# A change to a kernel

A Trainium2 kernel in raw Bass. Each change is traced through the code before it is run; then its result is given, and at the end why.

## The inputs

From the reference program:

~~~python
kernel_name = 'mk_macaron_d1_jaxref_r8_1d2403'
_drawn_inputs = setup_inputs
def setup_inputs(seed: int=0):
    np.random.seed(seed)
    _w = jnp.asarray
    def _L0_attn_setup():
        import jax, jax.numpy as jnp
        import numpy as np
        FP32_EPS = 1.1920929e-07
        def rms_norm(x):
            return x * jax.lax.rsqrt(jnp.mean(x * x, axis=-1, keepdims=True) + FP32_EPS)
        key = jax.random.key(seed)
        k1, k2, k3, k4 = jax.random.split(key, 4)
        n_embd, n_qkv = (128, 128)
        B, T = (4, 1024)
        def casted_init(k, out_f, in_f):
            s = 3.0 ** 0.5 * in_f ** (-0.5)
            return jax.random.uniform(k, (out_f, in_f), jnp.float32, -s, s)
        return {'x': jax.random.normal(k1, (B, T, n_embd), jnp.float32), 'w_qkv': casted_init(k2, 3 * n_qkv, n_embd), 'w_swiglu': casted_init(k3, 2 * n_embd, n_qkv), 'w_out': casted_init(k4, n_embd, n_embd)}
    _L0_attn_in = _L0_attn_setup()
    def _L0_ffn_setup():
        import jax, jax.numpy as jnp
        import numpy as np
        B, S, D, F, E, NS, K = (2, 128, 128, 512, 8, 8, 2)
        FS = F // NS
        key = jax.random.key(seed)
        ks = jax.random.split(key, 8)
        scale = 0.02
        return {'hidden_states': jax.random.normal(ks[0], (B, S, D), jnp.float32), 'gate_W': jax.random.normal(ks[1], (E, D), jnp.float32) * scale, 'w1_e': jax.random.normal(ks[2], (E, D, F), jnp.float32) * scale, 'w3_e': jax.random.normal(ks[3], (E, D, F), jnp.float32) * scale, 'w2_e': jax.random.normal(ks[4], (E, F, D), jnp.float32) * scale, 'w1_s': jax.random.normal(ks[5], (NS, D, FS), jnp.float32) * scale, 'w3_s': jax.random.normal(ks[6], (NS, D, FS), jnp.float32) * scale, 'w2_s': jax.random.normal(ks[7], (NS, FS, D), jnp.float32) * scale}
    _L0_ffn_in = _L0_ffn_setup()
    _d = {'L0_attn_x': _L0_attn_in['x'], 'L0_attn_w_qkv': _L0_attn_in['w_qkv'], 'L0_attn_w_swiglu': _L0_attn_in['w_swiglu'], 'L0_attn_w_out': _L0_attn_in['w_out'], 'L0_ffn_gate_W': _L0_ffn_in['gate_W'], 'L0_ffn_w1_e': _L0_ffn_in['w1_e'], 'L0_ffn_w3_e': _L0_ffn_in['w3_e'], 'L0_ffn_w2_e': _L0_ffn_in['w2_e'], 'L0_ffn_w1_s': _L0_ffn_in['w1_s'], 'L0_ffn_w3_s': _L0_ffn_in['w3_s'], 'L0_ffn_w2_s': _L0_ffn_in['w2_s']}
    _x0 = _d['L0_attn_x']
    _d['L0_attn_x'] = jax.random.normal(jax.random.fold_in(jax.random.key(seed), 1), (16, 256, 128), dtype=_x0.dtype)
    del _x0
    return _d
def setup_inputs(seed=0):
    import zlib
    import numpy as np
    out = dict(_drawn_inputs(seed))
    spreads = {}
    factors = {'L0_attn_w_qkv': 5.879,
     'L0_attn_w_swiglu': 5.195,
     'L0_attn_w_out': 5.105,
     'L0_ffn_gate_W': 8.0,
     'L0_ffn_w1_e': 8.0,
     'L0_ffn_w3_e': 8.0,
     'L0_ffn_w2_e': 8.0,
     'L0_ffn_w1_s': 8.0,
     'L0_ffn_w3_s': 8.0,
     'L0_ffn_w2_s': 8.0}
    for name, (base, spread) in spreads.items():
        noise = np.random.default_rng([zlib.crc32(name.encode()), seed]).standard_normal(out[name].shape)
        drawn = base * np.exp(spread * noise) if base else spread * noise
        out[name] = jnp.asarray(drawn.astype(out[name].dtype))
    for name, factor in factors.items():
        out[name] = (out[name] * factor).astype(out[name].dtype)
    return out
~~~

## The kernel

This version passes the check below. Parts that the changes do not touch are left out, as marked.

~~~python
import concourse.bass as bass
from concourse import mybir
from contextlib import ExitStack
P = 128
D = 128
NT = 4096
TILES = NT // P
E = 8
TOPK = 2
F = 512
FT = F // P
CH = 4
CHUNKS = TILES // CH
# ... lines 14 to 26 stand in the diff
ROW = D + TOPK
LN_EPS = 1e-5
# ... lines 29 to 31 left out
WCOLS = 1024
WPARTS = E * F // WCOLS
# ... lines 34 to 41 left out
FRONT = [7, 6]
# ... lines 43 to 54 left out
LN_STEPS = {}
# ... lines 56 to 58 left out
POOL_END = BATCHES + max(lag for _, lag in POOL_STAGES)
POOL_AHEAD = sum(len(chunks) for k, chunks in LN_STEPS.items() if k < POOL_END)
LN_AHEAD = sum(len(chunks) for chunks in LN_STEPS.values())
TURNED_STEP = {20: (0, 1), 21: (2,), 22: (3,), 23: (4,), 24: (5,)}
# ... lines 63 to 68 left out
i32 = mybir.dt.int32
ALU = mybir.AluOpType
ACT = mybir.ActivationFunctionType
X_AXIS = mybir.AxisListType.X
class Step:
    def __init__(self, r, u, unroll, first):
        self.r, self.u, self.unroll, self.first = r, u, unroll, first
        self.i = r * unroll + u
    @classmethod
    def of(cls, i, unroll):
        return cls(i // unroll, i % unroll, unroll, i)
    def past(self, n):
        return self.first >= n or not isinstance(self.r, int)
    def over(self, n):
        return self.r * (self.unroll // n) + self.u // n
def pipelined(eng, stages, count, unroll, guard=2, at=None, straight=False):
    deepest = max(d for _, d in stages)
    head = count if straight else -(-(deepest + guard) // unroll) * unroll
    def static(k):
        if at and k in at:
            at[k]()
        for stage, d in stages:
            i = k - d
            if 0 <= i < count:
                stage(Step.of(i, unroll))
    for k in range(min(head, count)):
        static(k)
    if count > head:
        with eng.Fori(0, (count - head) // unroll) as r:
            for u in range(unroll):
                for stage, d in stages:
                    k = head + u - d
                    stage(Step(r + k // unroll, k % unroll, unroll, k))
    for k in range(count, count + deepest):
        static(k)
class Chain:
    def __init__(self, eng, sem):
        self.eng, self.sem, self.n = eng, sem, 0
    def then(self, instruction):
        instruction.then_inc(self.sem, 1)
        self.n += 1
        self.eng.wait_ge(self.sem, self.n)
def macaron(nc, x, w_qkvT, w_swigluT, w_outT, gateT, w1_e, w3_e, w2_e, w1_s, w3_s, w2_s, out):
    ctx = ExitStack()
    with ctx:
        def sb(name, shape, dt=fp32):
            return ctx.enter_context(nc.sbuf_tensor(name, shape, dt))
        def ps(name, shape, dt=fp32):
            return ctx.enter_context(nc.psum_tensor(name, shape, dt))
        def sem(name):
            return ctx.enter_context(nc.semaphore(name))
        tokens = nc.dram_tensor("tokens", [NT, ROW], fp32, kind="Internal").ap()
# ... lines 121 to 130 left out
        X = sb("X", [P, TILES, D])
        W13H = sb("W13H", [P, 2, E * F], fp32r)
        memory = overlaid([("W13", [P, 2, E * F], fp32)], [("YF", [P, TOPK, TILES, D], fp32)],
                          [("W13L", [P, 2, E * F], fp32r)])
        W13, W13L, YF = memory["W13"], memory["W13L"], memory["YF"]
        W2 = sb("W2", [P, E * FT * D])
        W13SH = sb("W13SH", [P, 2, F], fp32r)
        memory = overlaid([("W13S", [P, 2, F], fp32)], [("W13SL", [P, 2, F], fp32r)])
# ... lines 139 to 144 left out
        ident = sb("ident", [P, P])
        ones = sb("ones", [P, P])
        upto = sb("upto", [P, P])
        before = sb("before", [P, P], bf16)
# ... lines 149 to 155 stand in the diff
        minus_half = sb("minus_half", [P, 3 * TB])
        rms_eps = sb("rms_eps", [P, 2, TB])
# ... lines 158 to 161 left out
        row_a = sb("row_a", [P, TILES])
        row_b = sb("row_b", [P, TILES])
# ... lines 164 to 176 stand in the diff
        pos_part = sb("pos_part", [P, 2, TOPK * TILES])
        is_choice = sb("is_choice", [P, TOPK, TILES_R])
        gate_parts = sb("gate_parts", [P, 2, GT, TOPK])
        gate = sb("gate", [P, 2, GT])
        found = sb("found", [P, TILES_R])
        source = sb("source", [P, TILES_R], i32)
        target = sb("target", [P, TILES_R], i32)
        at_stats = sb("at_stats", [P, 2, TB, 6])
# ... lines 185 to 191 left out
        qk_ss = sb("qk_ss", [P, 2, 2, TB])
        memory = overlaid(
# ... lines 194 to 200 stand in the diff
        prob = memory["prob"]
        cand = memory["cand"]
        onehot = [memory[f"onehot{k}"] for k in range(TOPK)]
# ... lines 204 to 216 stand in the diff
        memory = overlaid(
            [("Y", [P, 4, TOPK, TB, D], fp32), ("XNT", [P, NT], fp32)],
            [("hs", [P, 2, FT, CH * P], fp32),
             ("at_place", [P, DEEP, BATCH, P], bf16),
             ("in_tile", [P, DEEP, BATCH, TILES_R], bf16),
# ... lines 222 to 226 left out
        silu = memory["silu"]
# ... lines 228 to 230 left out
        memory = overlaid(
            [("xn", [P, 2, TB, D], fp32),
# ... lines 233 to 239 left out
             ("ya", [P, 2, TB, D], fp32),
             ("yT", [P, 2, TB * P], fp32),
# ... lines 242 to 248 stand in the diff
        sq = memory["sq"]
        wkv = memory["wkv"]
# ... lines 251 to 257 left out
        ag = memory["ag"]
        ha = memory["ha"]
# ... lines 260 to 265 stand in the diff
        psT = ps("psT", [P, 512])
        psY = ps("psY", [P, 512])
        x_in = [sem(f"x_in{c}") for c in range(CHUNKS)]
        small_in = sem("small_in")
        experts_in = sem("experts_in")
# ... lines 271 to 278 stand in the diff
        ln_stat = sem("ln_stat")
        ln_scaled = sem("ln_scaled")
# ... lines 281 to 294 left out
        w_off_done = sem("w_off_done")
# ... lines 296 to 302 left out
        g_full = sem("g_full")
        u_full = sem("u_full")
        silu_done = sem("silu_done")
        h_done = sem("h_done")
        sh_full = sem("sh_full")
        sh_added = sem("sh_added")
        rows_in = [sem(f"rows_in{p}") for p in range(RING)]
        xT_psum = sem("xT_psum")
        xT_done = sem("xT_done")
        xT_link = sem("xT_link")
# ... lines 313 to 320 stand in the diff
        y_sent = [sem(f"y_sent{p}") for p in range(2)]
        y_in = [sem(f"y_in{p}") for p in range(4)]
# ... lines 323 to 359 left out
        last_y = [psY, psT]
        block = ctx.enter_context(nc.Block())
        CONSTS = 13
        SHARED = CHUNKS * FT
        front = [chunks * FT for chunks in FRONT]
        def shared_at(l, k):
# ... lines 366 to 374 stand in the diff
            return 16 * (GT * whole - (GT - LAST) * short)
        def wait_apart(eng, semaphore, value):
            if isinstance(value, int):
# ... lines 378 to 388 left out
        def _(sp):
# ... lines 390 to 399 left out
            for l in range(2):
# ... lines 401 to 406 left out
                for p in range(2):
                    sp.wait_ge(y_sent[p], sent(l, p, GROUPS // 2))
# ... lines 409 to 433 left out
        def _(pool):
            one = Chain(pool, const_link)
            pool.memset(ones[:, :], 1.0).then_inc(consts, 1)
# ... lines 437 to 445 left out
            pool.affine_select(out=ident[:, :], in_=ident[:, :], compare_op=ALU.not_equal, fill=1.0,
                               base=0, pattern=[[-1, P]], channel_multiplier=1).then_inc(consts, 1)
            pool.affine_select(out=upto[:, :], in_=upto[:, :], compare_op=ALU.is_ge, fill=0.0,
                               base=0, pattern=[[1, P]], channel_multiplier=-1).then_inc(consts, 1)
            pool.affine_select(out=before[:, :], in_=before[:, :], compare_op=ALU.is_gt, fill=0.0,
                               base=0, pattern=[[1, P]], channel_multiplier=-1).then_inc(consts, 1)
            pool.iota(own_row[:, :], pattern=[[P, TILES_R]], base=TOPK * NT + 1, channel_multiplier=1,
                      allow_small_or_imprecise_dtypes=True).then_inc(consts, 1)
            pool.iota(column[:, :], pattern=[[1, P]], base=0, channel_multiplier=0,
                      allow_small_or_imprecise_dtypes=True).then_inc(consts, 1)
            pool.iota(partition[:, :], pattern=[[0, 1]], base=0, channel_multiplier=1,
# ... lines 457 to 463 stand in the diff
                pool.wait_ge(ln_stat, s.i + (l * CHUNKS + 1))
                pool.tensor_tensor(ln_rstd[:, s.u, :], ln_var[:, s.u, :], minus_half[:, 0:CH], ALU.pow)\
                    .then_inc(ln_scaled, 1)
            def add_routed(s):
                xs = X[:, bass.ds(s.i * TB, TB), :]
                pool.wait_ge(y_in[s.u % 4], 16 * TOPK * (s.over(4) + 1))
                if s.first == 0:
                    pool.wait_ge(sh_added, FRONT[0])
                if s.first == FRONT[0] * CH // TB:
                    pool.wait_ge(sh_added, CHUNKS)
                pool.tensor_tensor(xs, xs, Y[:, s.u % 4, 0, :, :], ALU.add).then_inc(add_link, 1)
                wait_apart(pool, add_link, s.i + 1)
                pool.tensor_tensor(xs, xs, Y[:, s.u % 4, 1, :, :], ALU.add).then_inc(routed_added, 1)
            for l in range(2):
# ... lines 478 to 486 left out
                for c in range(CHUNKS + LOW_LAG[l]):
# ... lines 488 to 491 left out
                    if c >= LOW_LAG[l]:
                        low_xnT(Step.of(c - LOW_LAG[l], 2))
                if l == 0:
# ... lines 495 to 501 stand in the diff
                pool.wait_ge(table_done, l + 1)
                pool.wait_ge(u_full, shared_at(l, RING * FT - 1) + 1)
                def fetch_row(g, t):
                    if t == 0 and g >= RING:
# ... lines 506 to 514 stand in the diff
                        pool.wait_ge(y_sent[g % 2], sent(l, g % 2, GROUPS // 2 - 1))
                    if last and t < LAST - 1:
                        pool.wait_ge(y_part, (LAST - 1) * l + t + 1)
                    elif last or t == 0:
                        pool.wait_ge(y_done, GROUPS * l + g + 1)
                    tile = g * GT + t
                    pool.indirect_dma_start(
                        results, bass.IndirectOffsetOnAxis(ap=target[:, tile:tile + 1], axis=0),
                        yout[:, g % 2, t, :], None).then_inc(y_sent[g % 2], 16)
# ... lines 524 to 533 left out
                def mean_square(s):
# ... lines 535 to 544 left out
                    pool.tensor_tensor(at_eps[:, u, :, :], at_ms[:, u, 2, :].unsqueeze(1).to_broadcast([P, 2, TB]),
                                       rms_eps[:, :, :], ALU.mult).then_inc(rms_terms, 1)
                def residual(s):
                    wait_apart(pool, xn_ready, s.i + 1)
                    xs = X[:, bass.ds(s.i * TB, TB), :]
                    pool.tensor_tensor(xs, xs, xn[:, s.u % 2, :, :], ALU.add).then_inc(xres_done, 1)
# ... lines 551 to 561 left out
                if l == 0:
# ... lines 563 to 569 left out
                    pipelined(pool, [(stages[n], d) for n, d in POOL_STAGES], BATCHES, 4, straight=True,
                              at={k: scale_ahead(chunks) for k, chunks in LN_STEPS.items() if k < POOL_END})
        @block.vector
        def _(dve):
            dve.wait_ge(consts, CONSTS)
            route = Chain(dve, route_link)
            def wide(ap, shape):
                return ap.unsqueeze(2).to_broadcast(shape)
            TE = [P, TILES, E]
            ET = [P, E, TILES]
            def stats(l, s):
# ... lines 581 to 584 left out
                base = 2 * CHUNKS * l
# ... lines 586 to 588 left out
                dve.wait_ge(ln_link, base + 2 * s.i + 1)
# ... lines 590 to 592 left out
                dve.wait_ge(ln_link, base + 2 * s.i + 2)
# ... lines 594 to 602 left out
            for l in range(2):
                def gated(hidden, s, turn):
                    dve.wait_ge(silu_done, turn + 1)
                    dve.wait_ge(u_full, turn + 1)
                    dve.tensor_tensor(hidden, silu[:, s.u % 2, :], psU[:, s.u % 2, :], ALU.mult).then_inc(h_done, 1)
                def gated_shared(s):
                    if s.past(2 * FT) and s.u % FT == 0:
                        dve.wait_ge(sh_full, s.over(FT) + (CHUNKS * l - 1))
# ... lines 611 to 613 left out
                def add_shared(c):
                    dve.wait_ge(sh_full, c + (CHUNKS * l + 1))
                    xs = X[:, c * CH:(c + 1) * CH, :].rearrange("p t d -> p (t d)")
                    dve.scalar_tensor_tensor(xs, psH[:, c % 2, :], 0.25 / NS, xs, ALU.mult, ALU.add)\
                       .then_inc(sh_added, 1)
# ... lines 619 to 651 left out
                dve.tensor_reduce(second[:, :], logit[:, :, :], X_AXIS, ALU.max).then_inc(second_found, 1)
# ... lines 653 to 659 left out
                dve.tensor_copy(chosen_rows[:, :], base[:, :]).then_inc(picked, 1)
                dve.wait_ge(expd, l + 1)
                route.then(dve.tensor_reduce(row_a[:, :], prob[:, :, :], X_AXIS, ALU.add))
                route.then(dve.reciprocal(row_b[:, :], row_a[:, :]))
                dve.tensor_scalar(XN[:, :, D], row_b[:, :], 0.25, None, ALU.mult)
                dve.scalar_tensor_tensor(XN[:, :, D + 1], row_b[:, :], 0.25, second_exp[:, :], ALU.mult, ALU.mult)\
                   .then_inc(gates_done, 1)
                shared_steps(1)
# ... lines 668 to 681 stand in the diff
                                                        ALU.add, ALU.add))
                    route.then(dve.tensor_tensor_scan(cum[:, :, :].rearrange(flat), not_first[:, :, :].rearrange(flat),
                                                      chosen[:, :, :].rearrange(flat), 0.0,
                                                      ALU.mult, ALU.add))
# ... lines 686 to 696 left out
                def batch(b):
                    at = slice(b * BATCH, (b + 1) * BATCH)
# ... lines 699 to 703 left out
                    cmp3 = [P, BATCH, TILES_R]
                    dve.tensor_tensor(in_tile[:, b % DEEP, :, :], column[:, 0:TILES_R].unsqueeze(1).to_broadcast(cmp3),
                                      wide(pos_part[:, 1, at], cmp3), ALU.is_equal).then_inc(tile_made, 1)
                    for m in range(BATCH):
                        i = dve.tensor_scalar(at_place[:, b % DEEP, m, :], column[:, :],
# ... lines 709 to 719 stand in the diff
                    place, rest = psT[:, 0:TILES_R], psT[:, TILES_R:2 * TILES_R]
                    first, spare = is_choice[:, 0, :], is_choice[:, 0, :]
                    other = is_choice[:, 1, :]
                    route.then(dve.tensor_copy(spare, place))
                    route.then(dve.scalar_tensor_tensor(found[:, :], rest, float(P), spare, ALU.mult, ALU.add))
# ... lines 725 to 735 left out
                    dve.tensor_scalar(first, other, -1.0, 1.0, ALU.mult, ALU.add).then_inc(choices_made, 1)
                slots_of()
                def copy_xT(s):
                    if s.u % GT:
                        return
                    g, par = s.over(GT), s.u // GT
# ... lines 742 to 748 stand in the diff
                    dve.tensor_copy(xTH[:, par, :, :].rearrange(flat), psT[:, :]).then_inc(xT_link, 1)
                    dve.wait_ge(gate_link, g + (GROUPS * l + 1))
                    dve.tensor_reduce(gate[:, par, 0:n], gate_parts[:, par, 0:n, :], X_AXIS, ALU.add)
                    dve.wait_ge(xT_link, g + (GROUPS * l + 1))
                    dve.tensor_tensor(xTL[:, par, :, :].rearrange(flat), psT[:, :],
                                      xTH[:, par, :, :].rearrange(flat).bitcast(fp32), ALU.subtract)\
                       .then_inc(xT_done, 1)
                taken = 0
                for k in range(SHARED):
                    if k == front[l] + 6 % FT:
                        copy_xT(Step.of(0, 2 * GT))
# ... lines 760 to 767 left out
                def gated_routed(s):
# ... lines 769 to 777 stand in the diff
                def copy_y_last(par, t):
# ... lines 779 to 785 stand in the diff
                        return
                    if s.u % GT != GT - 1:
                        return
                    g, par = s.over(GT), s.u // GT
# ... lines 790 to 797 stand in the diff
                    added = [0]
                    def add_half():
                        c, k = halves[added[0]]
                        if k == 0:
                            dve.wait_ge(yf_in[c], 16 * TOPK)
                        elif k > 0:
                            dve.wait_ge(last_link, (added[0] + 1) // 2)
                        if c >= FRONT[1] and (k == TOPK - 1 or c < CHUNKS - 1):
                            dve.wait_ge(sh_added, CHUNKS + c + 1)
# ... lines 807 to 809 left out
                        i.then_inc(last_link if k < TOPK - 1 else last_added, 1)
                    def add_sums(n):
# ... lines 812 to 814 left out
                        dve.tensor_tensor(xs, xs, last_y[n % 2][:, :], ALU.add).then_inc(last_added_sums, 1)
# ... lines 816 to 873 left out
                def scale_q(s):
                    dve.wait_ge(y_link, s.i * 2 + 1)
                    dve.scalar_tensor_tensor(ysc[:, s.u, :, :], tq[:, s.u, :, :], 1.0, rec[:, s.u, :, :],
                                             ALU.add, ALU.mult).then_inc(y_link, 1)
# ... lines 878 to 910 left out
                pipelined(dve, [(stages[n], d) for n, d in DVE_STAGES], BATCHES, 2, straight=True,
                          at={k: ln_ahead(chunks) for k, chunks in LN_STEPS.items()})
        @block.scalar
        def _(act):
            act.wait_ge(consts, CONSTS)
            for l in range(2):
# ... lines 917 to 925 left out
                def high_xnT(s):
                    act.wait_ge(logits_done, s.i + (CHUNKS * l + 1))
                    chunk = bass.ds(s.i * CH * P, CH * P)
                    act.activation(XNTH[:, chunk], XNT[:, chunk], ACT.Copy).then_inc(xnT_high, 1)
                if l == 0:
                    act.wait_ge(small_in, 64)
                    act.activation(W13SH[:, :, :], W13S[:, :, :], ACT.Copy).then_inc(ws_high, 1)
                def silu_of(s, turn):
                    act.wait_ge(g_full, turn + 1)
                    if turn >= 2:
                        act.wait_ge(h_done, turn - 1)
                    act.activation(silu[:, s.u % 2, :], psG[:, s.u % 2, :], ACT.Silu).then_inc(silu_done, 1)
# ... lines 938 to 962 left out
                else:
                    high = 0
# ... lines 965 to 982 left out
                for k in range(taken + 1, SHARED):
                    if k < front[l]:
                        silu_shared(k)
# ... lines 986 to 1005 stand in the diff
                    continue
                def copy_anT(s):
# ... lines 1008 to 1010 left out
                    act.activation(anT[:, s.u % 2, :], psT[:, 0:TB * P], ACT.Copy).then_inc(anT_done, 1)
# ... lines 1012 to 1038 left out
                def copy_yT(s):
# ... lines 1040 to 1042 left out
                    act.activation(yT[:, s.u % 2, :], psT[:, TB * P:2 * TB * P], ACT.Copy).then_inc(yT_done, 1)
                def tanh_g(s):
                    act.wait_ge(uv_psum, s.i + 1)
                    act.activation(tg[:, s.u % 2, :], psU[:, 1, 256:512], ACT.Tanh, scale=0.5).then_inc(tg_done, 1)
                stages = {"copy_yT": copy_yT, "tanh_g": tanh_g, "weights": weights, "copy_anT": copy_anT,
                          "squares": squares, "denominator": denominator}
                def copy_turned(c):
                    act.wait_ge(xnT_psum, CHUNKS + c + 1)
                    act.activation(XNT[:, c * CH * P:(c + 1) * CH * P], psG[:, c % 2, :], ACT.Copy).then_inc(xnT_done, 1)
# ... lines 1052 to 1064 left out
                pipelined(act, [(stages[n], d) for n, d in ACT_STAGES], BATCHES, 4, straight=True,
                          at={k: ahead(k) for k in range(act_end)})
# ... lines 1067 to 1069 left out
        def _(pe):
            pe.wait_ge(consts, CONSTS)
            pe.wait_ge(small_in, 64)
            def product(out, a_high, a_low, b_high, b_low):
                pe.matmul(out, a_high, b_high, start=True, stop=False)
                pe.matmul(out, a_high, b_low, start=False, stop=False)
# ... lines 1076 to 1084 stand in the diff
                    f = s.u % FT
                    if l == 0 and s.i == 0:
                        pe.wait_ge(ws_split, 1)
                    if f == 0:
                        pe.wait_ge(xnT_split, s.over(FT) + (CHUNKS * l + 1))
                    chunk = bass.ds(s.over(FT) * CH * P, CH * P)
                    tile = slice(f * P, (f + 1) * P)
                    turn = shared_at(l, s.i)
                    if s.past(2):
                        pe.wait_ge(silu_done, turn - 1)
                    product(psG[:, s.u % 2, :], W13SH[:, 0, tile], W13SL[:, 0, tile], XNTH[:, chunk], XNTL[:, chunk])\
                        .then_inc(g_full, 1)
                    if s.past(2):
                        pe.wait_ge(h_done, turn - 1)
                    product(psU[:, s.u % 2, :], W13SH[:, 1, tile], W13SL[:, 1, tile], XNTH[:, chunk], XNTL[:, chunk])\
                        .then_inc(u_full, 1)
# ... lines 1101 to 1125 left out
                def out_shared(s):
                    if s.u % FT:
                        return
                    c, par = s.over(FT), s.u // FT
                    pe.wait_ge(h_done, shared_at(l, s.i) + FT)
                    if s.past(2 * FT):
                        pe.wait_ge(sh_added, c + (CHUNKS * l - 1))
# ... lines 1133 to 1142 left out
                def batch(b):
                    pe.wait_ge(place_made, BATCHES_P * l + b + 1)
                    pe.wait_ge(pair_made, BATCHES_P * l + b + 1)
                    for m in range(BATCH):
                        i = pe.matmul(psT[:, 0:2 * TILES_R], at_place[:, b % DEEP, m, :],
                                      pair[:, b % DEEP, m, :, :].rearrange("p a j -> p (a j)"),
                                      start=(b + m == 0), stop=(b == BATCHES_P - 1 and m == BATCH - 1))
                    i.then_inc(batch_used, 1)
                def transpose_rows(s):
# ... lines 1152 to 1160 stand in the diff
                    for _ in range(PLAN[l].get(k - PLAN_LAG, 0)):
                        batch(batches)
                        batches += 1
                    if k < front[l]:
                        in_shared(Step.of(k, 2 * FT))
# ... lines 1166 to 1171 left out
                pe.wait_ge(w_off_done, l + 1)
                pe.wait_ge(experts_in, 48)
# ... lines 1174 to 1225 stand in the diff
                        pe.wait_ge(y_done, 2 * GROUPS)
                    if n >= 2:
                        pe.wait_ge(last_added_sums, n - 1)
                    chunk = slice(PE_CHUNKS[n] * CH, (PE_CHUNKS[n] + 1) * CH)
# ... lines 1230 to 1266 left out
                def cumulate(s):
# ... lines 1268 to 1270 left out
                    part = [wkv[:, s.u, t, :, :].rearrange("p a d -> p (a d)") for t in range(TB)]
# ... lines 1272 to 1329 left out
                pipelined(pe, [(stages[n], d) for n, d in PE_STAGES], BATCHES, 2, straight=True,
                          at={k: ahead(k) for k in TURNED_STEP})
# ... lines 1332 to 1362 left out
~~~

## The check

Each version is built for the chip and then run in the instruction-level simulator with its race detector on. The run must end, and the outputs must be finite and agree with the reference within bounds. A version can fail by a data race, a semaphore race, a deadlock, NaN or inf, wrong values, a read of memory that it has not written, or a refusal by the build. The simulator fills memory that was never written with NaN and refuses most reads of bytes that still belong to an earlier tile.

## Change 1, to the kernel above

~~~diff
--- before.py
+++ after.py
@@ -14,13 +14,16 @@
 SEQ = 256
 BATCHES = NT // SEQ
 TB = SEQ // P
-TILES_R = TOPK * NT // P + E
+PT = 2
+PAIR = PT * P
+PAIRS = TOPK * NT // PAIR + E - 1
+RUN = PT * PAIRS
+TILES_R = RUN
 GT = 4
-GROUPS = TILES_R // GT
-RUN = TOPK * NT // P + E - 1
+GROUPS = -(-RUN // GT)
 LAST = RUN - GT * (GROUPS - 1)
 RING = 3
-SEND_LAG = RING + 1
+SEND_LAG = RING + 2
 BATCH = 4
 DEEP = 4
 BATCHES_P = TOPK * TILES // BATCH
@@ -149,7 +152,7 @@
         ones16 = sb("ones16", [P, P], bf16)
         rev_e = sb("rev_e", [P, E])
         not_first = sb("not_first", [P, E, TILES])
-        tile_no = sb("tile_no", [P, TILES_R])
+        pair_no = sb("pair_no", [P, PAIRS])
         own_row = sb("own_row", [P, TILES_R])
         column = sb("column", [P, P], bf16)
         partition = sb("partition", [P, 1])
@@ -164,13 +167,13 @@
         second = sb("second", [P, TILES])
         second_exp = sb("second_exp", [P, TILES])
         chosen_rows = sb("chosen_rows", [P, E], bf16)
-        tile_bits = sb("tile_bits", [P, 2, E], i32)
-        ntile = sb("ntile", [P, E])
+        pair_bits = sb("pair_bits", [P, 2, E], i32)
+        npair = sb("npair", [P, E])
         tend = sb("tend", [P, E])
         tstart = sb("tstart", [P, E])
         base = sb("base", [P, E])
-        tile_e = sb("tile_e", [P, TILES_R])
-        w_off = sb("w_off", [P, TILES_R], i32)
+        pair_e = sb("pair_e", [P, PAIRS])
+        w_off = sb("w_off", [P, PAIRS], i32)
         posf = sb("posf", [P, TOPK, TILES])
         pos = sb("pos", [P, TOPK, TILES], i32)
         pos_bits = sb("pos_bits", [P, 2, TOPK, TILES], i32)
@@ -194,7 +197,7 @@
             [("xTH", [P, 2, GT, P], fp32r), ("xTL", [P, 2, GT, P], fp32r)],
             [(name, [P, TILES, E], fp32) for name in ("logit", "prob", "cand", "onehot0", "onehot1", "pick")] +
             [(name, [P, E, TILES], fp32) for name in ("chosen", "cum")] +
-            [("tile_cmp", [P, TILES_R, E], fp32)])
+            [("pair_cmp", [P, PAIRS, E], fp32)])
         xTH = memory["xTH"]
         xTL = memory["xTL"]
         logit = memory["logit"]
@@ -204,13 +207,11 @@
         pick = memory["pick"]
         chosen = memory["chosen"]
         cum = memory["cum"]
-        tile_cmp = memory["tile_cmp"]
+        pair_cmp = memory["pair_cmp"]
         memory = overlaid(
-            [("hr", [P, 2, F], fp32),
-             ("hT", [P, 2, FT, P], fp32),
+            [("hT", [P, 2, FT, PAIR], fp32),
              ("yout", [P, 2, GT, D], fp32)],
             [("XN", [P, TILES, ROW], fp32)])
-        hr = memory["hr"]
         hT = memory["hT"]
         yout = memory["yout"]
         XN = memory["XN"]
@@ -242,7 +243,13 @@
              ("tg", [P, 2, TB * P], fp32),
              ("ag", [P, 2, TB * P], fp32),
              ("ha", [P, 2, TB * P], fp32)],
-            [("rows", [P, RING, GT, ROW], fp32)],
+            [("rows", [P, RING, GT, ROW], fp32),
+             ("gap", [P, 4 * CH * P - RING * GT * ROW], fp32),
+             ("w_low1", [P, 2, F], fp32r),
+             ("last_chunks", [P, (CHUNKS - 6) * CH * P], fp32),
+             ("w_high0", [P, 2, F], fp32r),
+             ("w_low0", [P, 2, F], fp32r),
+             ("w_high1", [P, 2, F], fp32r)],
             [("XNTL", [P, NT], fp32r), ("XNTH", [P, NT], fp32r)])
         xn = memory["xn"]
         anT = memory["anT"]
@@ -260,6 +267,8 @@
         XNTH = memory["XNTH"]
         XNTL = memory["XNTL"]
         rows = memory["rows"]
+        w_high = [memory[f"w_high{n}"] for n in range(2)]
+        w_low = [memory[f"w_low{n}"] for n in range(2)]
         psG = ps("psG", [P, 2, 512])
         psU = ps("psU", [P, 2, 512])
         psH = ps("psH", [P, 2, 512])
@@ -271,8 +280,9 @@
         attn_in = sem("attn_in")
         ws_high = sem("ws_high")
         ws_split = sem("ws_split")
-        w_high = sem("w_high")
+        high_made = sem("high_made")
         w_split = sem("w_split")
+        pair_weights = sem("pair_weights")
         consts = sem("consts")
         const_link = sem("const_link")
         ln_link = sem("ln_link")
@@ -313,8 +323,6 @@
         table_link = sem("table_link")
         choices_made = sem("choices_made")
         gate_link = sem("gate_link")
-        hT_psum = sem("hT_psum")
-        hT_done = sem("hT_done")
         y_psum = sem("y_psum")
         y_done = sem("y_done")
         y_part = sem("y_part")
@@ -366,9 +374,11 @@
             return l * (SHARED + RUN) + (k if k < front[l] else RUN + k)
         first_routed = [l * (SHARED + RUN) + front[l] for l in range(2)]
         def fetched(l, g):
-            whole = l * GROUPS // RING + g // RING + 1
-            short = (l if g % RING == (GROUPS - 1) % RING else 0) + (1 if g == GROUPS - 1 else 0)
-            return 16 * (GT * whole - (GT - LAST) * short)
+            turn = l * GROUPS + g
+            short = sum(1 for n in range(turn % RING, turn + 1, RING) if n % GROUPS == GROUPS - 1)
+            return 16 * (GT * (turn // RING + 1) - (GT - LAST) * short)
+        def slot(l, g):
+            return (l * GROUPS + g) % RING
         def sent(l, par, groups):
             whole = l * GROUPS // 2 + groups
             short = 0 if par != (GROUPS - 1) % 2 else l + (1 if groups == GROUPS // 2 else 0)
@@ -457,7 +467,7 @@
                       allow_small_or_imprecise_dtypes=True).then_inc(consts, 1)
             pool.iota(rev_e[:, :], pattern=[[-1, E]], base=E, channel_multiplier=0,
                       allow_small_or_imprecise_dtypes=True).then_inc(consts, 1)
-            pool.iota(tile_no[:, :], pattern=[[1, TILES_R]], base=0, channel_multiplier=0,
+            pool.iota(pair_no[:, :], pattern=[[1, PAIRS]], base=0, channel_multiplier=0,
                       allow_small_or_imprecise_dtypes=True).then_inc(consts, 1)
             pool.wait_ge(consts, CONSTS)
             def scale_ln(l, s):
@@ -495,7 +505,7 @@
                     pool.wait_ge(place_made, BATCHES_P)
                     for j in range(2 * WPARTS):
                         w, cols = j % 2, bass.ds(j // 2 * WCOLS, WCOLS)
-                        pool.wait_ge(w_high, j + 1)
+                        pool.wait_ge(high_made, j + 1)
                         pool.tensor_tensor(W13L[:, w, cols], W13[:, w, cols],
                                            W13H[:, w, cols].bitcast(fp32), ALU.subtract).then_inc(w_split, 1)
                 pool.wait_ge(tokens_out, 16 * CHUNKS * (l + 1))
@@ -506,9 +516,9 @@
                         pool.wait_ge(xT_done, GROUPS * l + g - RING + 1)
                     tile = g * GT + t
                     pool.indirect_dma_start(
-                        rows[:, g % RING, t, :], None, tokens,
+                        rows[:, slot(l, g), t, :], None, tokens,
                         bass.IndirectOffsetOnAxis(ap=source[:, tile:tile + 1], axis=0))\
-                        .then_inc(rows_in[g % RING], 16)
+                        .then_inc(rows_in[slot(l, g)], 16)
                 def send_result(g, t):
                     last = g == GROUPS - 1
                     if last and t == 0:
@@ -668,14 +678,14 @@
                 def slots_of():
                     flat = "p e i -> p (e i)"
                     dve.wait_ge(ranked, l + 1)
-                    route.then(dve.tensor_scalar(tile_bits[:, 0, :], psY[:, E:2 * E], float(P - 1), None, ALU.add))
-                    route.then(dve.tensor_scalar(tile_bits[:, 1, :], tile_bits[:, 0, :], P.bit_length() - 1, None,
+                    route.then(dve.tensor_scalar(pair_bits[:, 0, :], psY[:, E:2 * E], float(PAIR - 1), None, ALU.add))
+                    route.then(dve.tensor_scalar(pair_bits[:, 1, :], pair_bits[:, 0, :], PAIR.bit_length() - 1, None,
                                                  ALU.logical_shift_right))
-                    route.then(dve.tensor_copy(ntile[:, :], tile_bits[:, 1, :]))
-                    route.then(dve.tensor_tensor_scan(tend[:, :], ones[:, 0:E], ntile[:, :], 0.0,
+                    route.then(dve.tensor_copy(npair[:, :], pair_bits[:, 1, :]))
+                    route.then(dve.tensor_tensor_scan(tend[:, :], ones[:, 0:E], npair[:, :], 0.0,
                                                       ALU.mult, ALU.add))
-                    route.then(dve.tensor_tensor(tstart[:, :], tend[:, :], ntile[:, :], ALU.subtract))
-                    dve.scalar_tensor_tensor(base[:, :], tstart[:, :], float(P), psY[:, 0:E], ALU.mult, ALU.add)\
+                    route.then(dve.tensor_tensor(tstart[:, :], tend[:, :], npair[:, :], ALU.subtract))
+                    dve.scalar_tensor_tensor(base[:, :], tstart[:, :], float(PAIR), psY[:, 0:E], ALU.mult, ALU.add)\
                        .then_inc(ranks_read, 1)
                     dve.wait_ge(ranks_read, l + 1)
                     route.then(dve.scalar_tensor_tensor(chosen[:, :, 0], base[:, :], -1.0, chosen[:, :, 0],
@@ -709,11 +719,11 @@
                                               pos_part[:, 0, b * BATCH + m:b * BATCH + m + 1], None, ALU.is_equal)
                     i.then_inc(place_made, 1)
                 def experts():
-                    cmp3 = [P, TILES_R, E]
-                    route.then(dve.tensor_tensor(tile_cmp[:, :, :], wide(tile_no[:, :], cmp3),
+                    cmp3 = [P, PAIRS, E]
+                    route.then(dve.tensor_tensor(pair_cmp[:, :, :], wide(pair_no[:, :], cmp3),
                                                  tend[:, :].unsqueeze(1).to_broadcast(cmp3), ALU.is_ge))
-                    route.then(dve.tensor_reduce(tile_e[:, :], tile_cmp[:, :, :], X_AXIS, ALU.add))
-                    dve.tensor_scalar(w_off[:, :], tile_e[:, :], float(E - 1), float(F),
+                    route.then(dve.tensor_reduce(pair_e[:, :], pair_cmp[:, :, :], X_AXIS, ALU.add))
+                    dve.tensor_scalar(w_off[:, :], pair_e[:, :], float(E - 1), float(F),
                                       ALU.min, ALU.mult).then_inc(w_off_done, 1)
                 def table():
                     dve.wait_ge(batch_used, BATCHES_P * (l + 1))
@@ -742,7 +752,7 @@
                     dve.wait_ge(xT_psum, g + (GROUPS * l + 1))
                     dve.wait_ge(choices_made, l + 1)
                     n = min(GT, RUN - g * GT)
-                    dve.tensor_tensor(gate_parts[:, par, 0:n, :], rows[:, g % RING, 0:n, D:ROW],
+                    dve.tensor_tensor(gate_parts[:, par, 0:n, :], rows[:, slot(l, g), 0:n, D:ROW],
                                       is_choice[:, :, g * GT:g * GT + n].rearrange("p a t -> p t a"),
                                       ALU.mult).then_inc(gate_link, 1)
                     flat = "p t c -> p (t c)"
@@ -769,9 +779,9 @@
                     turn = s.i + first_routed[l]
                     dve.wait_ge(silu_done, turn + 1)
                     dve.wait_ge(u_full, turn + 1)
-                    dve.scalar_tensor_tensor(hr[:, s.u % 2, :], silu[:, s.u % 2, :],
-                                             gate[:, s.over(GT) % 2, s.u % GT:s.u % GT + 1],
-                                             psU[:, s.u % 2, :], ALU.mult, ALU.mult).then_inc(h_done, 1)
+                    half = bass.ds(s.u % PT * (FT // PT), FT // PT)
+                    dve.tensor_tensor(hT[:, s.u // PT % 2, half, :].rearrange("p f c -> p (f c)"), silu[:, s.u % 2, :],
+                                      psU[:, s.u % 2, :], ALU.mult).then_inc(h_done, 1)
                 def copy_xT_later(s):
                     if s.i > 0:
                         copy_xT(s)
@@ -779,7 +789,8 @@
                     dve.wait_ge(y_psum, RUN * (l + 1) - LAST + t + 1)
                     if t == 0:
                         dve.wait_ge(y_sent[par], sent(l, par, GROUPS // 2 - 1))
-                    return dve.tensor_copy(yout[:, par, t, :], last_y[t % 2][:, t * D:(t + 1) * D])
+                    return dve.tensor_scalar(yout[:, par, t, :], last_y[t % 2][:, t * D:(t + 1) * D],
+                                             gate[:, par, t:t + 1], None, ALU.mult)
                 def copy_y(s):
                     if s.i >= RUN - LAST:
                         copy_y_last(s.u // GT, s.u % GT).then_inc(y_done if s.i == RUN - 1 else y_part, 1)
@@ -790,8 +801,9 @@
                     dve.wait_ge(y_psum, s.i + (RUN * l + 1))
                     if s.past(2 * GT):
                         dve.wait_ge(y_sent[par], sent(l, par, s.over(2 * GT)))
-                    dve.tensor_copy(yout[:, par, :, :].rearrange("p t d -> p (t d)"), psY[:, :]).then_inc(y_done, 1)
-                pipelined(dve, [(gated_routed, 2), (copy_y, 4), (copy_xT_later, 0)], RUN, 2 * GT,
+                    dve.tensor_tensor(yout[:, par, :, :], psY[:, :].rearrange("p (t d) -> p t d", t=GT),
+                                      wide(gate[:, par, :], [P, GT, D]), ALU.mult).then_inc(y_done, 1)
+                pipelined(dve, [(gated_routed, 4), (copy_y, 6), (copy_xT_later, 0)], RUN, 2 * GT,
                           straight=True)
                 if l == 1:
                     halves = [(c, k) for c in DVE_CHUNKS for k in range(TOPK)]
@@ -986,20 +998,34 @@
                     part = k - taken - 1
                     if l == 0 and part < 2 * WPARTS:
                         cols = bass.ds(part // 2 * WCOLS, WCOLS)
-                        act.activation(W13H[:, part % 2, cols], W13[:, part % 2, cols], ACT.Copy).then_inc(w_high, 1)
+                        act.activation(W13H[:, part % 2, cols], W13[:, part % 2, cols], ACT.Copy).then_inc(high_made, 1)
                     for _ in range(PLAN[l].get(k - 1, 0)):
                         pairs(batches)
                         batches += 1
-                def copy_hT(s):
-                    act.wait_ge(hT_psum, s.i + (RUN * l + 1))
-                    act.activation(hT[:, s.u % 2, :, :].rearrange("p j c -> p (j c)"), psH[:, s.u % 2, :],
-                                   ACT.Copy).then_inc(hT_done, 1)
-                def silu_routed(s):
-                    act.wait_ge(g_full, s.i + (first_routed[l] + 1))
-                    if s.i < 2:
-                        act.wait_ge(h_done, s.i + (first_routed[l] - 1))
-                    act.activation(silu[:, s.u % 2, :], psG[:, s.u % 2, :], ACT.Silu).then_inc(silu_done, 1)
-                pipelined(act, [(silu_routed, 0), (copy_hT, 1)], RUN, 2, straight=True)
+                def weights_of(p, part):
+                    if p >= PAIRS:
+                        return
+                    if part == 0 and p < PT:
+                        act.wait_ge(u_full, shared_at(l, (4 + 2 * p) * FT - 1) + 1)
+                    elif part == 0:
+                        act.wait_ge(u_full, first_routed[l] + PT * (p - 1))
+                    if p not in entries:
+                        entries[p] = act.value_load(w_off[0:1, p:p + 1], min_val=0, max_val=(E - 1) * F)
+                    kept, used = ((W13H, w_high), (W13L, w_low))[part]
+                    act.activation(used[p % 2][:, :, :], kept[:, :, bass.ds(entries[p], F)], ACT.Copy)\
+                       .then_inc(pair_weights, 1)
+                entries = {}
+                act.wait_ge(w_off_done, l + 1)
+                act.wait_ge(w_split, 2 * WPARTS)
+                for p in range(PT):
+                    weights_of(p, 0)
+                    weights_of(p, 1)
+                for k in range(RUN):
+                    silu_of(Step.of(k, 2), first_routed[l] + k)
+                    if k % PT == 1:
+                        weights_of(k // PT + PT, 0)
+                    elif k > 0:
+                        weights_of(k // PT - 1 + PT, 1)
                 for k in range(front[l], SHARED):
                     silu_shared(k)
                 if l == 1:
@@ -1076,9 +1102,9 @@
                 return pe.matmul(out, a_low, b_high, start=False, stop=True)
             entries = {}
             def table_entry(l, s):
-                key = (l, s.first, isinstance(s.r, int))
+                key = (l, s.i // PT)
                 if key not in entries:
-                    entries[key] = pe.value_load(w_off[0:1, bass.ds(s.i, 1)], min_val=0, max_val=(E - 1) * F)
+                    entries[key] = pe.value_load(w_off[0:1, s.i // PT:s.i // PT + 1], min_val=0, max_val=(E - 1) * F)
                 return entries[key]
             for l in range(2):
                 def in_shared(s):
@@ -1152,9 +1178,9 @@
                     if s.u % GT:
                         return
                     g, par = s.over(GT), s.u // GT
-                    pe.wait_ge(rows_in[g % RING], fetched(l, g))
+                    pe.wait_ge(rows_in[slot(l, g)], fetched(l, g))
                     for t in range(min(GT, RUN - g * GT)):
-                        i = pe.transpose(psT[:, t * P:(t + 1) * P], rows[:, g % RING, t, 0:D], ident[:, :])
+                        i = pe.transpose(psT[:, t * P:(t + 1) * P], rows[:, slot(l, g), t, 0:D], ident[:, :])
                     i.then_inc(xT_psum, 1)
                 batches = 0
                 for k in range(taken, SHARED + 1):
@@ -1174,52 +1200,38 @@
                 pe.wait_ge(w_split, 2 * WPARTS)
                 pe.wait_ge(ranks_read, l + 1)
                 def in_routed(s):
-                    par = s.u // GT
-                    high, low = xTH[:, par, s.u % GT, :], xTL[:, par, s.u % GT, :]
-                    cols = bass.ds(table_entry(l, s), F)
+                    par, turn = s.u // GT, s.i + first_routed[l]
+                    flat = "p t c -> p (t c)"
+                    tokens_of = bass.ds(s.u % GT // PT * PT, PT)
+                    high, low = xTH[:, par, tokens_of, :].rearrange(flat), xTL[:, par, tokens_of, :].rearrange(flat)
                     if s.u % GT == 0:
                         pe.wait_ge(xT_done, s.over(GT) + (GROUPS * l + 1))
-                    if s.i < 2:
-                        pe.wait_ge(silu_done, s.i + (first_routed[l] - 1))
-                    product(psG[:, s.u % 2, :], high, low, W13H[:, 0, cols], W13L[:, 0, cols]).then_inc(g_full, 1)
-                    if s.i < 2:
-                        pe.wait_ge(h_done, s.i + (first_routed[l] - 1))
-                    product(psU[:, s.u % 2, :], high, low, W13H[:, 1, cols], W13L[:, 1, cols]).then_inc(u_full, 1)
+                    if s.u % PT == 0:
+                        pe.wait_ge(pair_weights, PT * (PAIRS * l + s.i // PT + 1))
+                    for out, w, used, full in ((psG, 0, silu_done, g_full), (psU, 1, h_done, u_full)):
+                        pe.wait_ge(used, turn - 1)
+                        for j in range(FT // PT):
+                            f = s.u % PT * (FT // PT) + j
+                            cols, n = slice(f * P, (f + 1) * P), s.u // PT % 2
+                            i = product(out[:, s.u % 2, j * PAIR:(j + 1) * PAIR], w_high[n][:, w, cols],
+                                        w_low[n][:, w, cols], high, low)
+                        i.then_inc(full, 1)
                 def transpose_later(s):
                     if s.i > 0:
                         transpose_rows(s)
-                def transpose_h(s):
-                    pe.wait_ge(h_done, s.i + (first_routed[l] + 1))
-                    for f in range(FT):
-                        i = pe.transpose(psH[:, s.u % 2, f * P:(f + 1) * P], hr[:, s.u % 2, f * P:(f + 1) * P],
-                                         ident[:, :])
-                    i.then_inc(hT_psum, 1)
                 def out_routed(s):
                     at = table_entry(l, s)
-                    pe.wait_ge(hT_done, s.i + (RUN * l + 1))
+                    if s.u % PT == 0:
+                        pe.wait_ge(h_done, s.i + (first_routed[l] + PT))
                     if s.u % GT == 0 and s.past(GT):
                         pe.wait_ge(y_done, s.over(GT) + GROUPS * l)
                     t = s.u % GT
-                    into = psY
-                    if s.i >= RUN - LAST:
-                        into = last_y[t % 2]
-                        if t >= 2:
-                            pe.wait_ge(y_part, (LAST - 1) * l + t - 1)
+                    into = last_y[t % 2] if s.i >= RUN - LAST else psY
                     for f in range(FT):
-                        i = pe.matmul(into[:, t * D:(t + 1) * D], hT[:, s.u % 2, f, :],
+                        i = pe.matmul(into[:, t * D:(t + 1) * D], hT[:, s.u // PT % 2, f, s.u % PT * P:(s.u % PT + 1) * P],
                                       W2[:, bass.ds(at + f * D, D)], start=(f == 0), stop=(f == FT - 1))
                     i.then_inc(y_psum, 1)
-                def last_read():
-                    pe.wait_ge(sh_added, CHUNKS * l + FRONT[l])
-                def look_up(s):
-                    at = table_entry(l, s)
-                    for half in range(2):
-                        pe.lower_ap(W13H[:, half, bass.ds(at, F)])
-                        pe.lower_ap(W13L[:, half, bass.ds(at, F)])
-                    for f in range(FT):
-                        pe.lower_ap(W2[:, bass.ds(at + f * D, D)])
-                pipelined(pe, [(in_routed, 2), (look_up, 1), (transpose_h, 3), (out_routed, 4), (transpose_later, 0)],
-                          RUN, 2 * GT, at={3: last_read}, straight=True)
+                pipelined(pe, [(in_routed, 4), (out_routed, 6), (transpose_later, 0)], RUN, 2 * GT, straight=True)
                 def sum_results(n):
                     pe.wait_ge(yf_in[PE_CHUNKS[n]], 16 * TOPK)
                     if n == 0:
~~~

### Trace

1. Hunks in order.
- Constants: PT=2, PAIR=256, PAIRS=8192/256+7=39, RUN=TILES_R=78, GROUPS=20, LAST=78-76=2, SEND_LAG=5.
- `tile_no`, `tile_e` and `tile_cmp` become `pair_no`, `pair_e` and `pair_cmp`, 39 wide; `w_off` is [P,39].
- `hr` goes; `hT` is [P,2,4,256].
- The `rows` overlay gains `gap`, `w_low1`, `last_chunks`, `w_high0`, `w_low0`, `w_high1`.
- Semaphores: `high_made` (renamed) and `pair_weights` arrive; `hT_psum` and `hT_done` leave.
- `fetched` and `slot` index the ring by l*GROUPS+g, since 20 is not a multiple of 3.
- `slots_of` and `experts` count in pairs.
- `gated_routed` writes `hT` without the gate; both y copies multiply by `gate`; DVE delays go from (2, 4, 0) to (4, 6, 0).
- ACT loses `copy_hT` and gains `weights_of`.
- PE computes h transposed, loses `transpose_h`, `look_up` and `last_read`, and takes delays (4, 6, 0).

2. Ring counts. Layer 1, g=0 is turn 20, slot 2. `fetched` walks n=2,5,...,20, seven turns, none of them 19 mod 20: 16*28. Turn 19 is slot 1, n=1,...,19, seven turns with one short: 16*(28-2). Slot and count agree, since fetch, PE wait and DVE read all use `slot(l, g)`. Reuse is held by `xT_done` at g-RING+1, and at the start of layer 1 by `u_full`, which follows all of layer 0's routed steps.

3. Overlay, in floats: rows 0-1560, w_low1 2048-3072, last_chunks 3072-4096, w_high0 4096-5120, w_low0 5120-6144, w_high1 6144-7168. XNTL chunk c sits at 512c, XNTH at 4096+512c. So w_low1 lies on XNTL chunks 4-5, w_high0 on XNTH 0-1, w_low0 on XNTH 2-3, w_high1 on XNTH 4-5. Could ACT overwrite them early? For p=0 it waits for `shared_at(l, 15)+1`, chunks 0-3 finished; for p=1 `shared_at(l, 23)+1`, chunks 0-5. Chunks 6 and 7, which may run late (FRONT 7, 6), are untouched. This holds.

4. Weight prefetch. At ACT k=1, `weights_of(2, 0)` waits for `u_full` at first_routed+2, so pair 0's products have read slot 0. Its low half follows at k=2. PE's `in_routed(4)` waits for `pair_weights` 2*(2+1)=6; counts after p=0, 1, 2 are 2, 4, 6. ACT k=2 first needs `g_full` of turn 2, which PE issues before `in_routed(4)`, so no cycle. W13L comes from the pool before `w_split` reaches 8, and ACT waits for that.

5. PSUM of `in_routed`. Two products go to columns 0-255 and 256-511 of one bank. The second `start=True` clears the bank's bits, not its data, as the Trainium skill's PSUM page says, and the first group has already ended. `used` at turn-1 means turn-2 has been read: turn 28 waits for 27, which covers turn 26, the same parity because 28, 78 and 134 are even. Fine.

6. `hT`. The half index `s.u % 2 * 2`, plus j, matches f on PE. Slot `s.u // 2 % 2` is rewritten two pairs later: `gated_routed(4)` at DVE k=8 must follow `out_routed(0)` and `out_routed(1)`. It waits for `u_full` of turn 4, issued at PE k=8; there the stage list puts `in_routed(4)` before `out_routed(2)`, while `out_routed(0)` and `(1)` were at PE k=6 and 7. MATMULs complete in program order, so both have finished.

7. `psT` and `xTH` under the longer delay. `transpose_later(8)` at PE k=8 comes after `in_routed(4)`, which waited for `xT_done` 2, so group 1 has been read. `copy_xT` for group 2 at DVE k=8 overwrites `xTH[:, 0]`; `gated_routed(3)` at k=7 had waited for `u_full` of turn 3, so group 0's last read is over. The delay of 4 just fits.

8. `gate`. Its reader has moved from `gated_routed` to `copy_y`. Does `gate[:, par, :]`, two deep by group, live that long? The writer is `dve.tensor_reduce(gate[:, par, 0:n], ...)` in `copy_xT`, run for group g at DVE k=4g. The reader is `wide(gate[:, par, :], [P, GT, D])`, run when `s.u % GT == GT - 1` with delay 6, for group g at k=4g+3+6.
- Group 0: written before the loop, read at k=9.
- Group 2, same par 0: written at k=8.

So at k=8 the gates of group 2 replace those of group 0, and `copy_y(3)` at k=9 reads them. A middle trip: group 9 is read at k=45, group 11 (par 1) written at k=44. Only groups 18 and 19 escape, having no successor two on. Formerly the last read of group 0 was `gated_routed(3)` at k=5, ahead of k=8. The values are then finite but wrong for 18 of 20 groups.

9. Is the read at k=9 at least ordered after the write at k=8? Between them DVE issues the `xTL` subtract (`xT_done`) and `gated_routed(5)` (`h_done`). The waits before the read are `silu_done` and `u_full` for turn 5, and `y_psum` 4.
- `u_full` of turn 5 comes from PE k=9, and PE has by then waited only for `xT_done` 2 (group 1); group 2's is awaited at `in_routed(8)`, k=12.
- `y_psum` 4 needs `h_done` of pair 1, from DVE k=7.
- `y_sent` is not awaited, since `s.past(8)` is false for tile 3.
- `dve.wait_ge(xT_link, ...)` stands after the reduce, but its increment comes from the `xTH` copy issued before it.

No wait therefore follows completion of that reduce. The VectorE page states that same-engine program order does not make a read after write safe and asks for a semaphore. The kernel itself waits on `gate_link` and `xT_link` for just such DVE pairs, with another DVE instruction in between each time. This is an unordered write and read of `gate[:, 0, :]`. The old code's read was covered through `u_full`, which came after `xT_done` of its own group.

10. The rest, briefly. `last_y` with LAST=2: tile 76 goes to psY, 77 to psT, so the dropped `y_part` wait on PE has nothing to guard. `last_read` guarded psH, which routed work no longer writes. `sent` with GROUPS=20 stays whole. `copy_y_last` is `tensor_scalar` with a [P,1] SBUF scalar and one PSUM input; the other copy too has one PSUM input. Both are legal.

11. Weighing. One fault, on every schedule: the gate buffer is two groups deep while its reader now runs one step after the write two groups later. It shows first as the read at k=9 that nothing orders with the reduce at k=8, in layer 0, long before the outputs are compared; were that accepted, the results would still be scaled by another group's gates. The forecast is a data race on `gate`, with wrong values as the alternative.

Verdict before the run: it fails with a data race (chance of passing: 3 in 100).

### Result

The version failed with a data race.

~~~text
RaceCondition: Single-core race (core 0)
READ(gate) without proper synchronization with prior op WRITE(gate) which is DVE instruction #282, but this READ is only synchronized with DVE instructions through #281.
Prior Instruction I-2194 : DVE TensorReduce wait:S[gate_link]>=3 out=[dt.float32@gate_set:[[8, 128], [1, 4]]] in=[dt.float32@gate_parts_set:[[16, 128], [2, 4], [1, 2]]] op=AluOpType.add axis=AxisListType.X 
Current Instruction I-2201 : DVE TensorTensor wait:S[y_psum]>=4 out=[dt.float32@yout_set:[[1024, 128], [1, 512]]] in=[dt.float32@psY_set:[[512, 128], [1, 512]], dt.float32@gate_set:[[8, 128], [1, 4], [0, 128]]] op=AluOpType.mult  update:S[y_done]++1
~~~

## Trying a fix

Steps 8 and 9 found this fault: `TensorReduce` I-2194, DVE #282 waiting for `gate_link` 3, is group 2's write; `TensorTensor` I-2201, waiting for `y_psum` 4, is group 0's read, synchronized only through #281. The later reader needs a third `gate` slot.

~~~diff
--- before.py
+++ after.py
@@ -181,5 +181,5 @@
         is_choice = sb("is_choice", [P, TOPK, TILES_R])
         gate_parts = sb("gate_parts", [P, 2, GT, TOPK])
-        gate = sb("gate", [P, 2, GT])
+        gate = sb("gate", [P, RING, GT])
         found = sb("found", [P, TILES_R])
         source = sb("source", [P, TILES_R], i32)
@@ -759,5 +759,5 @@
                     dve.tensor_copy(xTH[:, par, :, :].rearrange(flat), psT[:, :]).then_inc(xT_link, 1)
                     dve.wait_ge(gate_link, g + (GROUPS * l + 1))
-                    dve.tensor_reduce(gate[:, par, 0:n], gate_parts[:, par, 0:n, :], X_AXIS, ALU.add)
+                    dve.tensor_reduce(gate[:, g % RING, 0:n], gate_parts[:, par, 0:n, :], X_AXIS, ALU.add)
                     dve.wait_ge(xT_link, g + (GROUPS * l + 1))
                     dve.tensor_tensor(xTL[:, par, :, :].rearrange(flat), psT[:, :],
@@ -791,5 +791,5 @@
                         dve.wait_ge(y_sent[par], sent(l, par, GROUPS // 2 - 1))
                     return dve.tensor_scalar(yout[:, par, t, :], last_y[t % 2][:, t * D:(t + 1) * D],
-                                             gate[:, par, t:t + 1], None, ALU.mult)
+                                             gate[:, (GROUPS - 1) % RING, t:t + 1], None, ALU.mult)
                 def copy_y(s):
                     if s.i >= RUN - LAST:
@@ -803,5 +803,5 @@
                         dve.wait_ge(y_sent[par], sent(l, par, s.over(2 * GT)))
                     dve.tensor_tensor(yout[:, par, :, :], psY[:, :].rearrange("p (t d) -> p t d", t=GT),
-                                      wide(gate[:, par, :], [P, GT, D]), ALU.mult).then_inc(y_done, 1)
+                                      wide(gate[:, g % RING, :], [P, GT, D]), ALU.mult).then_inc(y_done, 1)
                 pipelined(dve, [(gated_routed, 4), (copy_y, 6), (copy_xT_later, 0)], RUN, 2 * GT,
                           straight=True)
~~~

Group g is written at k=4g and read at 4g+9; its slot is rewritten at 4g+12, after `gate_link` from a later DVE instruction. The read follows `y_psum`, whose chain includes g's `xT_done`, issued after the reduce. Layer 1 restarts only after layer 0's reads. Four more floats per partition are outweighed by the narrower pair tables. The remaining risk is a fault in left-out code that this race hid. Chance of passing: 84 in 100.

The patched version passed the check.

The run confirms that three slots remove the race and that it hid no second fault that this check finds; the patched version was not run on a chip. It cures the fault, adds no wait and keeps the whole change for four more floats per partition. The forecast's "written at k=4g and read at 4g+9" fails at the ends: group 0 is written before the loop, and group 19 is read at k=82 and 83. All printed readers of `gate` are mended.

## Why change 1 failed

The deciding rule is the race detector's: a DVE read must be synchronized with an earlier DVE write of the same bytes, and program order on the engine does not count. Before the change group g was read at steps 4g+2 to 4g+5, ahead of the rewrite at 4g+8.

A chip would be harmed: in program order group 0 is scaled by group 2's gates (not run). Adding a semaphore alone would leave that.

The trace in hindsight. Step 8 decided it by setting write step 8 beside read step 9; step 9 then correctly showed that `u_full` of turn 5, `y_psum` 4 and the skipped `y_sent` wait leave the reduce uncovered.

Step 9 overstates in one phrase: the VectorE page "asks for a semaphore". That page says a semaphore, one intervening DVE op or forced strict ordering each remove the measured staleness, and adds that AWS's compiler treats such a pair as needing a semaphore. Two DVE ops stand between here, the `xTL` subtract and `gated_routed(5)`. The page's measurement and the message differ here; the checker still demands the ordering, and on a chip the wrong slot contents do the damage.

The result settles that the race is met before any comparison of values.

To carry over. When a multiply moves to a later pipeline stage, recount the slots of every operand it takes along: compare the new read step with the step at which that slot is next written, and check which wait orders the two.
